# A change to a kernel

A Trainium2 kernel in raw Bass. Each change is traced through the code before it is run; then its result is given, and at the end why.

## The inputs

From the reference program:

~~~python
kernel_name = 'mk_seq_postln_d1_jaxref_r8_3449e5'
~~~

The reference program's inputs, by name, type and shape:

~~~text
L0_attn_x: float32 [2, 1024, 256]
L0_attn_Wq: float32 [256, 256]
L0_attn_Wk: float32 [256, 64]
L0_attn_Wv: float32 [256, 64]
L0_attn_Wo: float32 [256, 256]
L0_ffn_router_w: float32 [8, 256]
L0_ffn_gate_up_proj: float32 [8, 256, 1024]
L0_ffn_down_proj: float32 [8, 512, 256]
L0_ffn_shared_gate_w: float32 [256, 512]
L0_ffn_shared_up_w: float32 [256, 512]
L0_ffn_shared_down_w: float32 [512, 256]
~~~

## The kernel

This version passes the check below. Parts that the changes do not touch are left out, as marked.

~~~python
import concourse.bass as bass
from concourse import mybir
from contextlib import ExitStack
F32 = mybir.dt.float32
BF16 = mybir.dt.bfloat16
I32 = mybir.dt.int32
ALU = mybir.AluOpType
ACT = mybir.ActivationFunctionType
AX = mybir.AxisListType
P = 128
B, T, C = 2, 1024, 256
NTOK = B * T
NH, NG, D = 16, 4, 16
HG = NH // NG
NU = B * NG
E, H, I = 8, 256, 512
KC = C // P
NT = NTOK // P
CH = 512
NCH = NTOK // CH
TPC = CH // P
FC = I // P
NQ = T // P
M_ROWS, AL_ROWS = 3, 4
ROW0 = M_ROWS + AL_ROWS
Q_PART = (0, 0, 0, 1, 1, 2)
K_PART = (0, 1, 2, 0, 1, 0)
K_RUNS = ((0, 3), (3, 2), (5, 1))
TH0 = ROW0 + D * len(Q_PART)
SUBS = 32
TH = NQ * (P // SUBS - 1)
KROWS = TH0 + TH
assert KROWS <= P
SCALE = float(D) ** -0.5
EPS = 1e-5
MT = NTOK // P + E - 1
NZ = 4
VW = D + 1
VP = 32
STEP = 3
LOOPS = (NU - 2) // STEP
assert LOOPS * STEP == NU - 2
CF_ID, CF_SEL, CF_IOTA, CF_LE, CF_THR = 0, 128, 256, 264, 328
CF_J = CF_THR + NT
CF_TOK = CF_J + MT
CF_N = CF_TOK + NT
CB_ID, CB_MQK, CB_TRI, CB_ONE = 0, 128, 256, 384
CB_N = 512
def row_max_tiles():
    tiles = []
    for qi in range(NQ):
        w = min(qi + 1, 4) * P
        heads = [[0, 1, 2, 3]] if qi == 0 else [[0, 1], [2], [3]] if qi == 1 else [[h] for h in range(HG)]
        tiles += [(qi, hs[0], len(hs), 0, w, False) for hs in heads]
        if qi >= 4:
            w = (qi - 3) * P
            per = max(1, 4 * P // w) if w != 3 * P else 1
            tiles += [(qi, h, per, 4 * P, w, True) for h in range(0, HG, per)]
    return tiles
def prob_group(s):
    tiles = []
    for j in range(4):
        if s <= j:
            tiles.append((j, 0, j, s, s == 0, s == j))
        else:
            qi, i, at = NQ - 1 - j, s - j - 1, NQ - 2 - 2 * j
            kb = i if i < at else qi if i == at else i - 1
            tiles.append((j, 1, qi, kb, i == 0, s == GROUPS - 1))
    return sorted(tiles, key=lambda tile: tile[2] != tile[3])
def first_tiles(n):
    lots, i = len(JOBS) - FIRST_A, n - FIRST_A
    return range(i * (NA - 1) // lots, (i + 1) * (NA - 1) // lots)
JOBS = [(c, k) for c in (0, 1) for k in (0, 2)] + [(0, 1), (1, 1)] + [(c, k) for c in (2, 3) for k in (0, 2)] + [
    (2, 1), (3, 1)]
NJ = len(JOBS)
UNIT0_JOBS = 4
FIRST_A = 8
A_TILES = row_max_tiles()
NA = len(A_TILES) + 1
GROUPS = 9
SB = 3
LEAD, AHEAD = 2, 14
LONG, SHORT = "SMSMSMWMSM", "SMSMSMWMS"
ORDER = (SHORT, LONG) * 4 + (SHORT,)
assert NA % 2 == 0 and GROUPS % STEP == 0 and sum(o.count("M") for o in ORDER) == NA
def max_index(u, t, last=False):
    if t == NA - 1:
        return u * NA + NA - 1 if last else (u + 1) * NA + LEAD - 1
    if isinstance(u, int) and u == 0:
        return t
    return u * NA + (t - 1 if t < LEAD else t)
def max_stream(u):
    own = [(u, t) for t in range(NA - 1)]
    if u == 0:
        return own
    return own[:LEAD] + [(u - 1, NA - 1)] + own[LEAD:] + ([(u, NA - 1)] if u == NU - 1 else [])
def layer(nc, x_d, xT_d, wq_d, wk_d, wv_d, wo_d, rt_d, gu_d, dn_d, sg_d, su_d, sd_d, cf_d, cb_d, al_d, one_d, zero_d, thq_d, thk_d,
          out_d):
    with ExitStack() as ctx:
        def sb(name, shape, dt=F32):
            return ctx.enter_context(nc.sbuf_tensor(name, shape, dt))
        def sem(name):
            return ctx.enter_context(nc.semaphore(name))
        qparts_d = nc.dram_tensor("qparts", [3, NU * HG * D, T], BF16, kind="Internal").ap()
        kparts_d = nc.dram_tensor("kparts", [3, NU * D, T], BF16, kind="Internal").ap()
        yT_d = nc.dram_tensor("yT", [2, 4, VP, B * NH, P], F32, kind="Internal").ap()
        rden_d = nc.dram_tensor("rden", [B, 2, 4, NH, P], F32, kind="Internal").ap()
        xs_d = nc.dram_tensor("xs", [MT * P, C + 1], F32, kind="Internal").ap()
        acc_d = nc.dram_tensor("acc", [NTOK + NZ, C], F32, kind="Internal").ap()
        ps = ctx.enter_context(nc.psum_tensor("ps", [P, 8, 512], F32))
# ... lines 111 to 113 left out
        Q6 = [qk16[:, i * HG * T:(i + 1) * HG * T].rearrange("p (h t) -> p h t", h=HG) for i in range(STEP)]
        k_at = STEP * HG * T
        K6 = [qk16[:, k_at + i * T:k_at + (i + 1) * T] for i in range(STEP)]
# ... lines 117 to 121 left out
        probs = sb("probs", [P, 3 * 4, 512])
# ... lines 123 to 134 left out
        cb = sb("cb", [P, CB_N], BF16)
# ... lines 136 to 150 left out
        xsT = [tmp[:, 3584 + i * 256:3584 + (i + 1) * 256].rearrange("p (k t) -> p k t", k=KC) for i in range(2)]
        z = [rows[:, i, 0:C] for i in range(NZ)]
        mx0 = sb("mx0", [P, HG, NQ])
        mx1 = sb("mx1", [P, HG, 4])
        mrest = sb("mrest", [P, HG * NQ])
        mparts = sb("mparts", [P, 3, HG * NQ], BF16)
        mrow = sb("mrow", [3 * HG * NQ, P], BF16)
# ... lines 158 to 162 left out
        lg = sb("lg", [P, NT, E])
        top = sb("top", [P, NT])
        eq = sb("eq", [P, NT, E])
        first = sb("first", [P, NT])
        oh = sb("oh", [P, NT, E])
        oh16 = sb("oh16", [P, NT, E], BF16)
        score = sb("score", [P, NT])
# ... lines 170 to 177 left out
        after = sb("after", [P, MT, E])
# ... lines 179 to 186 left out
        def hidden_part(c, f):
            return hT0 if f == 0 and c % 2 else hT[:, f, :]
        id16 = cb[:, CB_ID:CB_ID + P]
        mask_qk = cb[:, CB_MQK:CB_MQK + P]
        tri = cb[:, CB_TRI:CB_TRI + P]
        ones = cb[:, CB_ONE:CB_ONE + P]
        s_wq, s_w0, s_x, s_wo, s_wsh, s_wgu, s_wdn = (
# ... lines 194 to 200 left out
        s_vinit, s_vs = sem("s_vinit"), sem("s_vs")
        s_aps, s_amax, s_split, s_mparts, s_mrow = (
            sem(n) for n in ("s_aps", "s_amax", "s_split", "s_mparts", "s_mrow"))
        s_st, s_exp, s_mask, s_pv, s_yev = (sem(n) for n in ("s_st", "s_exp", "s_mask", "s_pv", "s_yev"))
        s_yst = [sem(f"s_yst{i}") for i in range(2)]
        s_den, s_rd, s_rds = sem("s_den"), sem("s_rd"), sem("s_rds")
        s_ch = [sem(f"s_ch{i}") for i in range(NCH)]
# ... lines 208 to 222 left out
        S_QK = 16 * (2 + len(Q_PART) + len(K_RUNS))
        def a_bank(u, t):
            if u == 0 and t < NA - 1:
                return t % 3
            return (0, 1, 7)[max_index(u, t, u == NU - 1) % 3]
        block = ctx.enter_context(nc.Block())
        @block.sync
        def _(sp):
            def wait_for(sem, value):
                sp.wait_ge(sem, value)
                sp.sem_inc(s_seen, 1)
            def load_unit(u, i):
                load_unit_head(u, i)
                load_unit_q(u, i)
                load_unit_k(u, i)
            def load_unit_head(u, i):
                sp.dma_start(Q6[i][0:M_ROWS, :, :].rearrange("p h t -> p (h t)"), zero_d).then_inc(s_qk[i], 16)
                sp.dma_start(K6[i][M_ROWS:ROW0, :], al_d[bass.ds(u * AL_ROWS, AL_ROWS), :]).then_inc(s_qk[i], 16)
            def load_unit_q(u, i):
                for s, part in enumerate(Q_PART):
                    r = ROW0 + s * D
                    sp.dma_start(Q6[i][r:r + D, :, :], qparts_d[part, bass.ds(u * HG * D, HG * D), :]
                                 .rearrange("(h d) t -> d h t", h=HG)).then_inc(s_qk[i], 16)
            def load_unit_k(u, i):
                for s, n in K_RUNS:
                    r = ROW0 + s * D
                    sp.dma_start(K6[i][r:r + n * D, :], kparts_d[0:n, bass.ds(u * D, D), :]).then_inc(s_qk[i], 16)
            def store_y(u, bank):
                wait_for(s_yev, u * 2 + (bank + 1 + 2))
                sp.dma_start(yT_d[bank].rearrange("j d h t -> (j d) h t")[:, bass.ds(u * HG, HG), :],
                             yU[:, bank, :].rearrange("p (h t) -> p h t", h=HG)).then_inc(s_yst[bank], 16)
            def max_rows(u, i, last=False):
                sp.wait_ge(s_amax, max_index(u, NA - 1, last) + 1)
                n = HG * NQ
                for p in range(3):
                    sp.dma_start(Q6[i][p:p + 1, :, :].rearrange("o h t -> o (h t)")
                                 .rearrange("o (a b) -> o a b", a=n),
                                 mrow[p * n:(p + 1) * n, :]).then_inc(s_mrow, 16)
            def load_den(b):
                sp.dma_start(den[:, b * P:(b + 1) * P],
                             yT_d[:, :, D, b * NH:(b + 1) * NH, :].rearrange("a j h t -> (a j) h t")
                             ).then_inc(s_den, 16)
            def store_rden(b):
                sp.wait_ge(s_rd, b + 1)
                sp.dma_start(rden_d[b].rearrange("a j h t -> (a j h) t"),
                             den[:, b * P:(b + 1) * P]).then_inc(s_rds, 16)
                sp.wait_ge(s_rds, 16 * (b + 1))
            def load_yT(c):
                b, n = c // 2, D // KC
                for kc in range(KC):
                    for j in range(TPC):
                        sp.dma_start(yTc[c % 3][:, kc, j * P:(j + 1) * P],
                                     yT_d[c % 2, j, kc * n:(kc + 1) * n, b * NH:(b + 1) * NH, :]
                                     ).then_inc(s_ch[c], 16)
            def load_rden(c):
                sp.dma_start(rdc[c % 2].rearrange("h (j t) -> h j t", j=TPC),
                             rden_d[c // 2, c % 2].rearrange("j h t -> h j t")).then_inc(s_ch[c], 16)
            def step(u, k, last=False, more=True):
                if more:
                    sp.wait_ge(s_pv, u * GROUPS + 3)
                    load_unit(u + 2, (k + 2) % STEP)
                store_y(u, 0)
                if not last:
                    max_rows(u + 1, (k + 1) % STEP, isinstance(u, int) and u == NU - 2)
                store_y(u, 1)
            def load_x(c):
                sp.dma_start(xTc[:, c], xT_d[:, c * CH:(c + 1) * CH].rearrange("(k p) t -> p k t", p=P)
                             ).then_inc(s_xT[c], 16)
# ... lines 291 to 354 left out
            def load_tile(j, k):
                sp.dma_start(xs[k], xs_d[bass.ds(j * P, P), :]).then_inc(s_xs[k], 16)
# ... lines 357 to 373 left out
        def _(pe):
# ... lines 375 to 386 left out
            def values(c):
                pe.wait_ge(s_vT, c + 1)
                if c >= 1:
                    pe.wait_ge(s_vev, c)
                for t in range(TPC):
                    mm = pe.transpose(ps[:, 3, t * NG * D:(t + 1) * NG * D], vT[:, t * P:(t + 1) * P],
                                      cf[NG * D:P, CF_ID + NG * D:CF_ID + P])
                mm.then_inc(s_vps, 1)
            def max_tile(u, k, t):
                bank = a_bank(u, t)
                i = max_index(u, t, u == NU - 1)
                if i >= 3:
                    pe.wait_ge(s_amax, i - 2)
                if t == NA - 1:
                    pe.wait_ge(s_mparts, u + 1)
                    pe.transpose(ps[0:3 * HG * NQ, bank, 0:P // 2].bitcast(BF16),
                                 mparts[:, :, :].rearrange("p a b -> p (a b)"), id16).then_inc(s_aps, 1)
                    return
                qi, h0, nh, k0, w, _ = A_TILES[t]
                diag = qi * P - k0
                for i in range(nh):
                    q = Q6[k][0:KROWS, h0 + i, qi * P:(qi + 1) * P]
                    o = ps[:, bank, i * w:(i + 1) * w]
                    masked = diag < w
                    mm = pe.matmul(o, q, K6[k][0:KROWS, k0:k0 + w], start=True, stop=not masked)
                    if masked:
                        mm = pe.matmul(o[:, diag:diag + P], id16, mask_qk, start=False, stop=True)
                mm.then_inc(s_aps, 1)
            def score(u, s, p):
                k, i = u % STEP, u * (4 * GROUPS) + 4 * s + p
                _, _, qi, kb, _, _ = prob_group(s)[p]
                if s == 0 and p == 0:
                    pe.wait_ge(s_mrow, u * 48 + 48)
                    pe.wait_ge(s_vs, u + 1)
                pe.wait_ge(s_exp, i + 1)
                o = ps[:, 4 + i % SB, :]
                pe.matmul(o, K6[k][0:KROWS, kb * P:(kb + 1) * P], Q6[k][0:KROWS, :, qi * P:(qi + 1) * P],
                          start=True, stop=True).then_inc(s_st, 1)
            def weigh(u, s):
                pe.wait_ge(s_exp, u * (4 * GROUPS) + 4 * s + 4 + SB)
                if s <= 1:
                    pe.wait_ge(s_yev, u * 2 + s + 1)
                if s < GROUPS - 1:
                    pe.wait_ge(s_mask, u * (GROUPS - 1) + s + 1)
                for p, (j, bank, _, kb, begins, ends) in enumerate(prob_group(s)):
                    mm = pe.matmul(ps[32 * j:32 * j + VP, 2 + bank, :], Vs[:, u % STEP, kb, :],
                                   probs[:, 4 * (s % 3) + p, :], start=begins, stop=ends, skip_group_check=True)
                mm.then_inc(s_pv, 1)
            def some(todo, n):
                for v, t in todo[:n]:
                    if t == 0:
                        pe.wait_ge(s_qk[v % STEP], S_QK * (v // STEP + 1))
                    max_tile(v, v % STEP, t)
                del todo[:n]
            def step(u):
                todo = max_stream(u + 1)[AHEAD:] if u + 1 < NU else []
                if u + 2 < NU:
                    todo += max_stream(u + 2)[:AHEAD]
                for s in range(1, GROUPS + 1):
                    at = 0
                    for c in ORDER[s - 1]:
                        if c == "M":
                            some(todo, 1)
                        elif c == "W":
                            weigh(u, s - 1)
                        elif s < GROUPS or u + 1 < NU:
                            score(u + s // GROUPS, s % GROUPS, at)
                            at += 1
                assert not todo
# ... lines 456 to 474 left out
            def spread(c):
                pe.wait_ge(s_ch[c], 16 * (KC * TPC + 1))
                if c >= 2:
                    pe.wait_ge(s_yn, c - 1)
                pe.matmul(ps[:, c % 2, :], sel, rdc[c % 2], start=True, stop=True).then_inc(s_rb, 1)
# ... lines 480 to 506 left out
            def gate_up(n):
                c, f = n // FC, n % FC
                if n >= 2:
                    pe.wait_ge(s_h, n - 1)
                for w, bank, done in ((wsg, 0, s_g), (wsu, 1, s_u)):
                    for kc in range(KC):
                        mm = pe.matmul(ps[:, bank + 2 * (n % 2), :], w[:, kc, f * P:(f + 1) * P],
                                       x1T[:, kc, c * CH:(c + 1) * CH], start=kc == 0, stop=kc == KC - 1)
                    mm.then_inc(done, 1)
# ... lines 516 to 525 left out
            def rows_T(j):
                k = j % 2
                pe.wait_ge(s_xs[k], (j // 2 + 1) * 16)
                if j >= 1:
                    pe.wait_ge(s_ete, j)
                for kc in range(KC):
                    mm = pe.transpose(ps[:, 6, kc * P:(kc + 1) * P], xs[k][:, kc * P:(kc + 1) * P], idf)
                mm.then_inc(s_et, 1)
# ... lines 534 to 586 left out
            def hidden_T(j):
                k = j % 2
                pe.wait_ge(s_eh, j + 1)
                if j >= 2:
                    pe.wait_ge(s_ehe, j - 1)
                for f in range(FC):
                    mm = pe.transpose(ps[:, 4 + k, f * P:(f + 1) * P], eh[k][:, f * P:(f + 1) * P], idf)
                mm.then_inc(s_eht, 1)
            def expert_down(j):
                pe.wait_ge(s_ehe, j + 1)
                if j >= 1:
                    pe.wait_ge(s_z, j)
                for f in range(FC):
                    mm = pe.matmul(ps[:, 7, 0:H], ehT[j % 2][:, f, :],
                                   wdn[:, bass.ds(experts[j] * (FC * H) + f * H, H)],
                                   start=f == 0, stop=f == FC - 1)
                mm.then_inc(s_ed, 1)
# ... lines 604 to 615 left out
        def _(act):
            def put_values(c):
                act.wait_ge(s_vps, c + 1)
                b = c // 2
                for t in range(TPC):
                    kb = (c % 2) * TPC + t
                    ins = act.activation(V_all[:, b * NG:(b + 1) * NG, kb, 0:D],
                                         ps[:, 3, t * NG * D:(t + 1) * NG * D].rearrange("p (g d) -> p g d", g=NG),
                                         ACT.Copy)
                ins.then_inc(s_vev, 1)
            later_loads = [(x_all[:], x_d, s_x), (wo[:], wo_d, s_wo), (rt[:], rt_d, s_wo), (wsg[:], sg_d, s_wsh),
                           (wsu[:], su_d, s_wsh), (wsd[:], sd_d, s_wsh)]
            for n in range(NJ):
                c, k = JOBS[n]
                m = P if k < 2 else NG * D
                act.wait_ge(s_prj, n + 1)
                if n >= 3:
                    act.wait_ge(s_pw[n % 3], 16 * (n // 3))
                act.activation(parts0[n % 3][0:m, 0, :], ps[0:m, 4 + n % 4, :], ACT.Copy).then_inc(s_ph, 1)
                i = 2 * (n - FIRST_A - 1)
                for dst, src, done in later_loads[i:i + 2] if i >= 0 else []:
                    act.dma_start(dst, src.rearrange("(k p) n -> p k n", p=P)).then_inc(done, 16)
                if k == 2:
                    if c >= 1:
                        act.wait_ge(s_vps, c)
                    act.activation(vT, ps[NG * D:P, 4 + n % 4, :], ACT.Copy).then_inc(s_vT, 1)
                if n and JOBS[n - 1][1] == 2:
                    put_values(JOBS[n - 1][0])
            def weights(u, s):
                for p in range(4):
                    act.wait_ge(s_st, u * (4 * GROUPS) + 4 * s + p + 1)
                    if p == 0:
                        act.wait_ge(s_pv, u * GROUPS + s + 1)
                    act.activation(probs[:, 4 * (s % 3) + p, :], ps[:, 4 + (4 * s + p) % SB, :], ACT.Exp, scale=SCALE
                                   ).then_inc(s_exp, 1)
            def step(u, last=False):
                for s in range(1, GROUPS):
                    weights(u, s)
                    if s == 4:
                        act.wait_ge(s_pv, u * GROUPS + 4 + 3)
                        act.wait_ge(s_yst[0], u * 16 + 16)
                        act.activation(yU[:, 0, :], ps[:, 2, :], ACT.Copy).then_inc(s_yev, 1)
                if not last:
                    weights(u + 1, 0)
                act.wait_ge(s_pv, u * GROUPS + GROUPS + 3)
                act.wait_ge(s_yst[1], u * 16 + 16)
                act.activation(yU[:, 1, :], ps[:, 3, :], ACT.Copy).then_inc(s_yev, 1)
            weights(0, 0)
            with act.Fori(0, LOOPS, 1) as it:
                for k in range(STEP):
                    step(it * STEP + k)
            for u in range(LOOPS * STEP, NU):
                step(u, last=u == NU - 1)
            for c in range(NCH):
                for kc in range(KC):
                    act.wait_ge(s_tp, KC * c + kc + 1)
                    act.activation(x1T[:, kc, c * CH:(c + 1) * CH], ps[:, 4 + kc, :], ACT.Copy).then_inc(s_x1T, 1)
            act.wait_ge(s_rt, 2)
            act.activation(score[:], top[:], ACT.Exp, scale=-1.0).then_inc(s_ez, 1)
            for n in range(NCH * FC):
                act.wait_ge(s_g, n + 1)
# ... lines 677 to 679 left out
            def rows_T(j):
                k = j % 2
                act.wait_ge(s_et, j + 1)
                if j >= 2:
                    act.wait_ge(s_eu, j - 1)
                act.activation(xsT[k].rearrange("p k t -> p (k t)"), ps[:, 6, 0:C], ACT.Copy).then_inc(s_ete, 1)
                act.activation(tok[:, j:j + 1], xs[k][:, C:C + 1], ACT.Copy).then_inc(s_tok, 1)
            def silu(j):
                k = j % 2
                act.wait_ge(s_eg, j + 1)
                if j >= 2:
                    act.wait_ge(s_eh, j - 1)
                act.activation(esG[k], ps[:, 2 * k, :], ACT.Silu).then_inc(s_es, 1)
            def hidden_T(j):
                k = j % 2
                act.wait_ge(s_eht, j + 1)
                if j >= 2:
                    act.wait_ge(s_ed, j - 1)
                act.activation(ehT[k].rearrange("p f t -> p (f t)"), ps[:, 4 + k, :], ACT.Copy).then_inc(s_ehe, 1)
# ... lines 699 to 707 left out
        @block.vector
        def _(dve):
            def reduce_tile(u, t):
                qi, h0, nh, k0, w, second = A_TILES[t]
                dve.wait_ge(s_aps, max_index(u, t) + 1)
                o = mx1[:, h0:h0 + nh, qi - 4] if second else mx0[:, h0:h0 + nh, qi]
                dve.tensor_reduce(o, ps[:, a_bank(u, t), 0:nh * w].rearrange("p (h w) -> p h w", h=nh), AX.X,
                                  ALU.max).then_inc(s_amax, 1)
            for n in range(NJ):
                m = P if JOBS[n][1] < 2 else NG * D
# ... lines 718 to 722 left out
                dve.wait_ge(s_pr, n + 1)
                dve.tensor_copy(md, rest).then_inc(s_pm, 1)
                if n >= FIRST_A:
                    for t in first_tiles(n):
                        reduce_tile(0, t)
            dve.wait_ge(s_vev, NCH)
            dve.memset(credit[:, 0:1], 0.0).then_inc(s_exp, SB)
            dve.memset(credit[:, 1:2], 0.0).then_inc(s_pv, 3)
            dve.memset(credit[:, 2:3], 0.0).then_inc(s_yev, 2)
            dve.memset(credit[:, 3:4], 0.0).then_inc(s_yst[0], 16)
            dve.memset(credit[:, 4:5], 0.0).then_inc(s_yst[1], 16)
            def split_max(u):
                dve.wait_ge(s_amax, max_index(u, NA - 2) + 1)
                dve.tensor_tensor(mx0[:, :, 4:NQ], mx0[:, :, 4:NQ], mx1[:], ALU.max).then_inc(s_split, 1)
                dve.wait_ge(s_split, u * 4 + 1)
                m = mx0[:, :, :].rearrange("p h q -> p (h q)")
                dve.tensor_scalar(mparts[:, 0, :], m, -1.0, None, ALU.mult).then_inc(s_split, 1)
                dve.wait_ge(s_split, u * 4 + 2)
                dve.scalar_tensor_tensor(mrest[:], m, -1.0, mparts[:, 0, :], ALU.mult, ALU.subtract
                                         ).then_inc(s_split, 1)
                dve.wait_ge(s_split, u * 4 + 3)
                dve.tensor_copy(mparts[:, 1, :], mrest[:]).then_inc(s_split, 1)
                dve.wait_ge(s_split, u * 4 + 4)
                dve.tensor_tensor(mparts[:, 2, :], mrest[:], mparts[:, 1, :], ALU.subtract).then_inc(s_mparts, 1)
            def turned_max(u):
                dve.wait_ge(s_aps, max_index(u, NA - 1, u == NU - 1) + 1)
                if u > 0:
                    dve.wait_ge(s_mrow, u * 48)
                dve.tensor_copy(mrow[:], ps[0:3 * HG * NQ, a_bank(u, NA - 1), 0:P // 2].bitcast(BF16)
                                ).then_inc(s_amax, 1)
            split_max(0)
            for u in range(1, NU):
                for v, t in max_stream(u):
                    if t == NA - 1:
                        turned_max(v)
                    else:
                        reduce_tile(v, t)
                        if t == NA - 2:
                            split_max(v)
            def invert(b):
                dve.wait_ge(s_den, 16 * (b + 1))
                dve.reciprocal(den[:, b * P:(b + 1) * P], den[:, b * P:(b + 1) * P]).then_inc(s_rd, 1)
            invert(0)
            def normalise(c):
                dve.wait_ge(s_rb, c + 1)
                dve.tensor_tensor(yTc[c % 3], yTc[c % 3], ps[:, c % 2:c % 2 + 1, :].broadcast_to([P, KC, CH]), ALU.mult
                                  ).then_inc(s_yn, 1)
            def residual(c):
                for n in range(c * TPC, (c + 1) * TPC):
                    dve.wait_ge(s_op, n + 1)
                    dve.tensor_tensor(x_all[:, n, :], ps[:, 2 + n % 2, 0:C], x_all[:, n, :], ALU.add).then_inc(s_res, 1)
                    dve.wait_ge(s_res, n + 1)
                    dve.bn_stats(bst[:, n, :], x_all[:, n, :]).then_inc(s_bn, 1)
                for i, n in enumerate(range(c * TPC, (c + 1) * TPC)):
                    dve.wait_ge(s_bn, 2 * TPC * c + i + 1)
                    dve.bn_aggr(mv[:, n, :], bst[:, n, :]).then_inc(s_bn, 1)
            def scale_rows(c):
                for n in range(c * TPC, (c + 1) * TPC):
                    ins = dve.tensor_scalar(x_all[:, n, :], x_all[:, n, :], mv[:, n, 0:1], rstd[:, n:n + 1],
                                            ALU.subtract, ALU.mult)
                return ins
# ... lines 784 to 796 left out
            def chain(ins):
                count[0] += 1
                ins.then_inc(s_rt, 1)
                dve.wait_ge(s_rt, count[0])
            def over_e(ap):
                return ap.rearrange("p (n o) -> p n o", o=1).broadcast_to([P, NT, E])
# ... lines 803 to 814 left out
            def hidden(n):
                c, f = n // FC, n % FC
                dve.wait_ge(s_sg, n + 1)
                dve.wait_ge(s_u, n + 1)
                if f == 0 and c >= 2:
                    dve.wait_ge(s_dn, TPC * (c - 1))
                elif f >= 1 and c >= 1:
                    dve.wait_ge(s_dn, TPC * c)
                dve.tensor_tensor(hidden_part(c, f), sG[n % 2], ps[:, 2 * (n % 2) + 1, :], ALU.mult).then_inc(s_h, 1)
# ... lines 824 to 859 left out
            def hidden_rows(j):
                k = j % 2
                dve.wait_ge(s_es, j + 1)
                dve.wait_ge(s_eu, j + 1)
                if j >= 2:
                    dve.wait_ge(s_eht, j - 1)
                dve.tensor_tensor(eh[k], esG[k], ps[:, 2 * k + 1, :], ALU.mult).then_inc(s_eh, 1)
            def add_rows(j):
                k = j % NZ
                dve.wait_ge(s_ed, j + 1)
                dve.wait_ge(s_zin[k], (j // NZ + 1) * 16)
                dve.tensor_tensor(z[k], ps[:, 7, 0:H], z[k], ALU.add).then_inc(s_z, 1)
                dve.wait_ge(s_z, j + 1)
                dve.bn_stats(zst[k][:], z[k]).then_inc(s_zst, 1)
                dve.wait_ge(s_zst, j + 1)
                dve.bn_aggr(zmv[k][:], zst[k][:]).then_inc(s_zmv, 1)
            def finish(j):
                k = j % NZ
                dve.wait_ge(s_zmv, j + 1)
                dve.wait_ge(s_zrs, 2 * j + 2)
                dve.tensor_scalar(z[k], z[k], zmv[k][:, 0:1], zrs[k][:], ALU.subtract, ALU.mult).then_inc(s_fin, 1)
# ... lines 881 to 889 left out
        def _(pool):
            pool.memset(V_all[:, :, :, D:VW], 1.0).then_inc(s_vinit, 1)
            pool.memset(Vs[:], 0.0).then_inc(s_vinit, 1)
            pool.memset(rows[:, :, 0:C], 0.0).then_inc(s_zero, 1)
            for i in range(NZ):
                pool.memset(rows[:, i::NZ, C:C + 1], float(NTOK + i)).then_inc(s_zero, 1)
            pool.memset(half[:], -0.5).then_inc(s_half, 1)
            for n in range(NJ):
                m = P if JOBS[n][1] < 2 else NG * D
                pool.wait_ge(s_pm, n + 1)
                pool.tensor_tensor(parts0[n % 3][0:m, 2, :], rest0[n % 3][0:m, :], parts0[n % 3][0:m, 1, :],
                                   ALU.subtract).then_inc(s_pl, 1)
            pool.wait_ge(s_vinit, 2)
            pool.wait_ge(s_vev, NCH)
            def values(u, k):
                pool.tensor_copy(Vs[:, k, :, 0:VW], V_all[:, bass.ds(u, 1), :, :].rearrange("p o n d -> p (o n) d")
                                 ).then_inc(s_vs, 1)
            for u in range(2):
                values(u, u)
            def load_gate_up(e):
                pool.dma_start(wgu[:, e * KC * 2 * I:(e + 1) * KC * 2 * I].rearrange("p (k n) -> p k n", k=KC),
                               gu_d[e].rearrange("(k p) n -> p k n", p=P)).then_inc(s_wgu, 16)
            def zero_slots():
                pool.wait_ge(s_zero, 1 + NZ)
                xs_t = xs_d.rearrange("(n p) c -> p n c", p=P)
                pool.dma_start(xs_t[:, 0:NT, :], rows[:]).then_inc(s_zf, 16)
                pool.dma_start(xs_t[:, NT:MT, :], rows[:, 0:MT - NT, :]).then_inc(s_zf, 16)
                pool.dma_start(acc_d[NTOK:NTOK + NZ, :], rows[0:NZ, 0, 0:C]).then_inc(s_zf, 16)
            zero = pool.to_reg(0.0)
            def mask_probs(u, s):
                pool.wait_ge(s_exp, u * (4 * GROUPS) + 4 * s + 1 + SB)
                tile = probs[:, 4 * (s % 3), :].rearrange("p (h t) -> p h t", h=HG)
                pool.affine_select(tile, tile, [[0, HG], [1, P]], ALU.is_ge, zero, base=0, channel_multiplier=-1
                                   ).then_inc(s_mask, 1)
            for u in range(NU):
                for s in range(GROUPS - 1):
                    mask_probs(u, s)
                    if s == 1 and u + 2 < NU:
                        pool.wait_ge(s_pv, u * GROUPS + 3)
                        values(u + 2, (u + 2) % STEP)
                    if s == 3 and u == 1:
                        zero_slots()
                    if s in (3, 5) and 2 <= u < NU - 2:
                        load_gate_up(2 * u - 4 + s // 5)
            def inverse_root(c, done, value, out_sem, n_out):
                v = slice(c * TPC, (c + 1) * TPC)
                pool.wait_ge(done, value)
                pool.tensor_scalar(rstd[:, v], mv[:, v, 1], EPS, None, ALU.add).then_inc(s_half, 1)
                pool.wait_ge(s_half, n_out)
                pool.tensor_tensor(rstd[:, v], rstd[:, v], half[:, v], ALU.pow).then_inc(out_sem, 1)
# ... lines 940 to 954 left out
            def fetch(j):
                pool.wait_ge(s_tok, j + 1)
                if j >= NZ:
                    pool.wait_ge(s_out[j % NZ], (j // NZ) * 16)
                pool.indirect_dma_start(z[j % NZ], None, acc_d, bass.IndirectOffsetOnAxis(ap=tok[:, j:j + 1], axis=0)
                                        ).then_inc(s_zin[j % NZ], 16)
            def spread_of(j):
                k = j % NZ
                pool.wait_ge(s_zmv, j + 1)
                pool.tensor_scalar(zrs[k][:], zmv[k][:, 1:2], EPS, None, ALU.add).then_inc(s_zrs, 1)
                pool.wait_ge(s_zrs, 2 * j + 1)
                pool.tensor_tensor(zrs[k][:], zrs[k][:], half[:, 0:1], ALU.pow).then_inc(s_zrs, 1)
            def store(j):
                pool.wait_ge(s_fin, j + 1)
                pool.indirect_dma_start(out_d, bass.IndirectOffsetOnAxis(ap=tok[:, j:j + 1], axis=0), z[j % NZ], None
                                        ).then_inc(s_out[j % NZ], 16)
# ... lines 971 to 979 left out
def constants():
# ... lines 981 to 987 left out
    cf[:, CF_LE:CF_LE + E * E] = (np.arange(E)[None, :] <= np.arange(E)[:, None]).ravel()
    cf[:, CF_J:CF_J + MT] = np.arange(MT)
    cf[:, CF_TOK:CF_TOK + NT] = np.arange(NT)[None, :] * P + np.arange(P)[:, None]
    big = -3e38
    a = np.arange(P)
    cb = np.zeros((P, CB_N), np.float32)
    cb[:, CB_ID:CB_ID + P] = np.eye(P)
    cb[:, CB_MQK:CB_MQK + P] = np.where(a[None, :] > a[:, None], big, 0)
    cb[:, CB_TRI:CB_TRI + P] = a[:, None] < a[None, :]
    cb[:, CB_ONE:CB_ONE + P] = 1
    cb = cb.astype(bf16)
    base = 2.0 ** (-2.0 ** -1)
# ... lines 1000 to 1007 left out
    zero = np.zeros((M_ROWS, HG * T), bf16)
    at = np.array([t for t in range(T) if t % P and t % SUBS == 0])
    thk = (np.arange(T)[None, :] >= at[:, None]).astype(bf16)
    thq = np.tile(np.where(np.arange(T)[None, :] < at[:, None], -1e37, 0), (1, HG)).astype(bf16)
    return {"cf": cf, "cb": cb, "al": al, "one": one, "zero": zero, "thq": thq, "thk": thk}
def kernel(L0_attn_x, L0_attn_Wq, L0_attn_Wk, L0_attn_Wv, L0_attn_Wo, L0_ffn_router_w, L0_ffn_gate_up_proj,
# ... lines 1014 to 1027 left out
    aps = [nc.dram_tensor(f"in_{n}", a.shape, mybir.dt.from_np(a.dtype), kind="ExternalInput").ap()
           for n, a in arrays.items()]
    out = nc.dram_tensor("out", (NTOK + NZ, C), F32, kind="ExternalOutput").ap()
# ... lines 1031 to 1034 left out
~~~

## The check

Each version is built for the chip and then run in the instruction-level simulator with its race detector on. The run must end, and the outputs must be finite and agree with the reference within bounds. A version can fail by a data race, a semaphore race, a deadlock, NaN or inf, wrong values, a read of memory that it has not written, or a refusal by the build. The simulator fills memory that was never written with NaN and refuses most reads of bytes that still belong to an earlier tile. The race detector takes semaphore waits and drains, with what follows from them, as order. Queue order serves between TensorE's matmuls and transposes, except in the row-tile case below; on another engine it does not order a compute instruction's write after an earlier compute instruction's read, whatever the distance. It also counts as data races, when nothing orders them, two engines on one PSUM bank and 32-partition quadrant, reads included; two matmuls from different row tiles of one tiling mode into one bank and quadrant; and two Pool instructions in which different Q7 cores both read or both write the same 16 partitions, the cores being counted from each operand's start partition. A wait on an engine's compute instruction covers its earlier compute instructions. Most reads of SBUF or PSUM bytes last written under another tensor's name are refused, padding included.

## Change 1, to the kernel above

~~~diff
--- before.py
+++ after.py
@@ -44,19 +44,23 @@
 CF_J = CF_THR + NT
 CF_TOK = CF_J + MT
 CF_N = CF_TOK + NT
-CB_ID, CB_MQK, CB_TRI, CB_ONE = 0, 128, 256, 384
-CB_N = 512
+CB_ID, CB_TRI, CB_ONE = 0, 128, 256
+CB_N = 384
 def row_max_tiles():
-    tiles = []
+    beside = []
+    for qi in range(1, NQ):
+        w = min(qi, 4) * P
+        per = 4 * P // w if w != 3 * P else 1
+        beside += [(qi, h, per, 0, w, LEFT) for h in range(0, HG, per)]
+        if qi > 4:
+            w = (qi - 4) * P
+            per = 4 * P // w if w != 3 * P else 1
+            beside += [(qi, h, per, 4 * P, w, RIGHT) for h in range(0, HG, per)]
+    tiles, n = [], len(beside) - 1
     for qi in range(NQ):
-        w = min(qi + 1, 4) * P
-        heads = [[0, 1, 2, 3]] if qi == 0 else [[0, 1], [2], [3]] if qi == 1 else [[h] for h in range(HG)]
-        tiles += [(qi, hs[0], len(hs), 0, w, False) for hs in heads]
-        if qi >= 4:
-            w = (qi - 3) * P
-            per = max(1, 4 * P // w) if w != 3 * P else 1
-            tiles += [(qi, h, per, 4 * P, w, True) for h in range(0, HG, per)]
-    return tiles
+        tiles.append((qi, 0, HG, qi * P, P, DIAG))
+        tiles += beside[n * qi // NQ:n * (qi + 1) // NQ]
+    return tiles + beside[n:]
 def prob_group(s):
     tiles = []
     for j in range(4):
@@ -70,19 +74,23 @@
 def first_tiles(n):
     lots, i = len(JOBS) - FIRST_A, n - FIRST_A
     return range(i * (NA - 1) // lots, (i + 1) * (NA - 1) // lots)
+LEFT, RIGHT, DIAG = range(3)
 JOBS = [(c, k) for c in (0, 1) for k in (0, 2)] + [(0, 1), (1, 1)] + [(c, k) for c in (2, 3) for k in (0, 2)] + [
     (2, 1), (3, 1)]
 NJ = len(JOBS)
 UNIT0_JOBS = 4
 FIRST_A = 8
+LEAD, AHEAD = 2, 14
+BEHIND, ND = 4, 2
 A_TILES = row_max_tiles()
 NA = len(A_TILES) + 1
+BESIDE = NA - 1 - NQ
+LEAD_BESIDE = sum(tile[5] != DIAG for tile in A_TILES[:LEAD])
 GROUPS = 9
 SB = 3
-LEAD, AHEAD = 2, 14
 LONG, SHORT = "SMSMSMWMSM", "SMSMSMWMS"
-ORDER = (SHORT, LONG) * 4 + (SHORT,)
-assert NA % 2 == 0 and GROUPS % STEP == 0 and sum(o.count("M") for o in ORDER) == NA
+ORDER = (SHORT, LONG) * 4 + ("SMSMSMWS",)
+assert GROUPS % STEP == 0 and sum(o.count("M") for o in ORDER) == NA
 def max_index(u, t, last=False):
     if t == NA - 1:
         return u * NA + NA - 1 if last else (u + 1) * NA + LEAD - 1
@@ -94,6 +102,24 @@
     if u == 0:
         return own
     return own[:LEAD] + [(u - 1, NA - 1)] + own[LEAD:] + ([(u, NA - 1)] if u == NU - 1 else [])
+def is_diag(t):
+    return t < NA - 1 and A_TILES[t][5] == DIAG
+def reduce_order(u):
+    own, late = max_stream(u), []
+    out = []
+    for at, (v, t) in enumerate(own):
+        if is_diag(t):
+            late.append((at + BEHIND, (v, t)))
+        else:
+            out.append((v, t))
+        while late and late[0][0] <= at:
+            out.append(late.pop(0)[1])
+    assert not late
+    return out
+FREED_BY_ACT = [is_diag(t) for u in range(NU) for _, t in max_stream(u)]
+def freed(i):
+    n = sum(FREED_BY_ACT[:i + 1])
+    return i + 1 - n, n
 def layer(nc, x_d, xT_d, wq_d, wk_d, wv_d, wo_d, rt_d, gu_d, dn_d, sg_d, su_d, sd_d, cf_d, cb_d, al_d, one_d, zero_d, thq_d, thk_d,
           out_d):
     with ExitStack() as ctx:
@@ -151,7 +177,8 @@
         xsT = [tmp[:, 3584 + i * 256:3584 + (i + 1) * 256].rearrange("p (k t) -> p k t", k=KC) for i in range(2)]
         z = [rows[:, i, 0:C] for i in range(NZ)]
         mx0 = sb("mx0", [P, HG, NQ])
-        mx1 = sb("mx1", [P, HG, 4])
+        mx1 = sb("mx1", [P, HG, 3])
+        dg = [sb(f"dg{i}", [P, HG * P])[:, :] for i in range(ND)]
         mrest = sb("mrest", [P, HG * NQ])
         mparts = sb("mparts", [P, 3, HG * NQ], BF16)
         mrow = sb("mrow", [3 * HG * NQ, P], BF16)
@@ -163,6 +190,7 @@
         lg = sb("lg", [P, NT, E])
         top = sb("top", [P, NT])
         eq = sb("eq", [P, NT, E])
+        mxd, mxs = eq[:, 0:HG, :], eq[:, HG:2 * HG, :]
         first = sb("first", [P, NT])
         oh = sb("oh", [P, NT, E])
         oh16 = sb("oh16", [P, NT, E], BF16)
@@ -187,7 +215,6 @@
         def hidden_part(c, f):
             return hT0 if f == 0 and c % 2 else hT[:, f, :]
         id16 = cb[:, CB_ID:CB_ID + P]
-        mask_qk = cb[:, CB_MQK:CB_MQK + P]
         tri = cb[:, CB_TRI:CB_TRI + P]
         ones = cb[:, CB_ONE:CB_ONE + P]
         s_wq, s_w0, s_x, s_wo, s_wsh, s_wgu, s_wdn = (
@@ -201,6 +228,7 @@
         s_vinit, s_vs = sem("s_vinit"), sem("s_vs")
         s_aps, s_amax, s_split, s_mparts, s_mrow = (
             sem(n) for n in ("s_aps", "s_amax", "s_split", "s_mparts", "s_mrow"))
+        s_dcopy, s_dcut, s_dmax = (sem(n) for n in ("s_dcopy", "s_dcut", "s_dmax"))
         s_st, s_exp, s_mask, s_pv, s_yev = (sem(n) for n in ("s_st", "s_exp", "s_mask", "s_pv", "s_yev"))
         s_yst = [sem(f"s_yst{i}") for i in range(2)]
         s_den, s_rd, s_rds = sem("s_den"), sem("s_rd"), sem("s_rds")
@@ -225,6 +253,8 @@
             if u == 0 and t < NA - 1:
                 return t % 3
             return (0, 1, 7)[max_index(u, t, u == NU - 1) % 3]
+        def turn_count(u, last=False):
+            return NU * BESIDE + NU if last else (u + 1) * BESIDE + u + 1 + LEAD_BESIDE
         block = ctx.enter_context(nc.Block())
         @block.sync
         def _(sp):
@@ -252,7 +282,7 @@
                 sp.dma_start(yT_d[bank].rearrange("j d h t -> (j d) h t")[:, bass.ds(u * HG, HG), :],
                              yU[:, bank, :].rearrange("p (h t) -> p h t", h=HG)).then_inc(s_yst[bank], 16)
             def max_rows(u, i, last=False):
-                sp.wait_ge(s_amax, max_index(u, NA - 1, last) + 1)
+                sp.wait_ge(s_amax, turn_count(u, last))
                 n = HG * NQ
                 for p in range(3):
                     sp.dma_start(Q6[i][p:p + 1, :, :].rearrange("o h t -> o (h t)")
@@ -396,21 +426,20 @@
                 bank = a_bank(u, t)
                 i = max_index(u, t, u == NU - 1)
                 if i >= 3:
-                    pe.wait_ge(s_amax, i - 2)
+                    beside, diag = freed(i - 3)
+                    if FREED_BY_ACT[i - 3]:
+                        pe.wait_ge(s_dcopy, diag)
+                    else:
+                        pe.wait_ge(s_amax, beside)
                 if t == NA - 1:
                     pe.wait_ge(s_mparts, u + 1)
                     pe.transpose(ps[0:3 * HG * NQ, bank, 0:P // 2].bitcast(BF16),
                                  mparts[:, :, :].rearrange("p a b -> p (a b)"), id16).then_inc(s_aps, 1)
                     return
                 qi, h0, nh, k0, w, _ = A_TILES[t]
-                diag = qi * P - k0
                 for i in range(nh):
-                    q = Q6[k][0:KROWS, h0 + i, qi * P:(qi + 1) * P]
-                    o = ps[:, bank, i * w:(i + 1) * w]
-                    masked = diag < w
-                    mm = pe.matmul(o, q, K6[k][0:KROWS, k0:k0 + w], start=True, stop=not masked)
-                    if masked:
-                        mm = pe.matmul(o[:, diag:diag + P], id16, mask_qk, start=False, stop=True)
+                    mm = pe.matmul(ps[:, bank, i * w:(i + 1) * w], Q6[k][0:KROWS, h0 + i, qi * P:(qi + 1) * P],
+                                   K6[k][0:KROWS, k0:k0 + w], start=True, stop=True)
                 mm.then_inc(s_aps, 1)
             def score(u, s, p):
                 k, i = u % STEP, u * (4 * GROUPS) + 4 * s + p
@@ -623,6 +652,12 @@
                                          ps[:, 3, t * NG * D:(t + 1) * NG * D].rearrange("p (g d) -> p g d", g=NG),
                                          ACT.Copy)
                 ins.then_inc(s_vev, 1)
+            def copy_diag(u, t, bank):
+                n = NQ * u + A_TILES[t][0]
+                act.wait_ge(s_aps, max_index(u, t) + 1)
+                if A_TILES[t][0] >= ND or not (isinstance(u, int) and u == 0):
+                    act.wait_ge(s_dmax, n - (ND - 1))
+                act.activation(dg[A_TILES[t][0] % ND], ps[:, bank, :], ACT.Copy).then_inc(s_dcopy, 1)
             later_loads = [(x_all[:], x_d, s_x), (wo[:], wo_d, s_wo), (rt[:], rt_d, s_wo), (wsg[:], sg_d, s_wsh),
                            (wsu[:], su_d, s_wsh), (wsd[:], sd_d, s_wsh)]
             for n in range(NJ):
@@ -641,31 +676,50 @@
                     act.activation(vT, ps[NG * D:P, 4 + n % 4, :], ACT.Copy).then_inc(s_vT, 1)
                 if n and JOBS[n - 1][1] == 2:
                     put_values(JOBS[n - 1][0])
-            def weights(u, s):
-                for p in range(4):
-                    act.wait_ge(s_st, u * (4 * GROUPS) + 4 * s + p + 1)
-                    if p == 0:
-                        act.wait_ge(s_pv, u * GROUPS + s + 1)
-                    act.activation(probs[:, 4 * (s % 3) + p, :], ps[:, 4 + (4 * s + p) % SB, :], ACT.Exp, scale=SCALE
-                                   ).then_inc(s_exp, 1)
-            def step(u, last=False):
-                for s in range(1, GROUPS):
-                    weights(u, s)
+                if n > FIRST_A:
+                    for t in first_tiles(n - 1):
+                        if is_diag(t):
+                            copy_diag(0, t, a_bank(0, t))
+            for t in first_tiles(NJ - 1):
+                if is_diag(t):
+                    copy_diag(0, t, a_bank(0, t))
+            for v, t in max_stream(1)[:AHEAD]:
+                if is_diag(t):
+                    copy_diag(v, t, a_bank(v, t))
+            def weight(u, s, p):
+                act.wait_ge(s_st, u * (4 * GROUPS) + 4 * s + p + 1)
+                if p == 0:
+                    act.wait_ge(s_pv, u * GROUPS + s + 1)
+                act.activation(probs[:, 4 * (s % 3) + p, :], ps[:, 4 + (4 * s + p) % SB, :], ACT.Exp, scale=SCALE
+                               ).then_inc(s_exp, 1)
+            def step(u, like):
+                todo = max_stream(like + 1)[AHEAD:] if like + 1 < NU else []
+                if like + 2 < NU:
+                    todo += max_stream(like + 2)[:AHEAD]
+                for s in range(1, GROUPS + 1):
+                    at = 0
+                    for c in ORDER[s - 1]:
+                        if c == "M" and todo:
+                            v, t = todo.pop(0)
+                            if is_diag(t):
+                                copy_diag(u + v - like, t, a_bank(v, t))
+                        elif c == "S" and (s < GROUPS or like + 1 < NU):
+                            weight(u + s // GROUPS, s % GROUPS, at)
+                            at += 1
                     if s == 4:
                         act.wait_ge(s_pv, u * GROUPS + 4 + 3)
                         act.wait_ge(s_yst[0], u * 16 + 16)
                         act.activation(yU[:, 0, :], ps[:, 2, :], ACT.Copy).then_inc(s_yev, 1)
-                if not last:
-                    weights(u + 1, 0)
                 act.wait_ge(s_pv, u * GROUPS + GROUPS + 3)
                 act.wait_ge(s_yst[1], u * 16 + 16)
                 act.activation(yU[:, 1, :], ps[:, 3, :], ACT.Copy).then_inc(s_yev, 1)
-            weights(0, 0)
+            for p in range(4):
+                weight(0, 0, p)
             with act.Fori(0, LOOPS, 1) as it:
                 for k in range(STEP):
-                    step(it * STEP + k)
+                    step(it * STEP + k, k)
             for u in range(LOOPS * STEP, NU):
-                step(u, last=u == NU - 1)
+                step(u, u)
             for c in range(NCH):
                 for kc in range(KC):
                     act.wait_ge(s_tp, KC * c + kc + 1)
@@ -708,9 +762,14 @@
         @block.vector
         def _(dve):
             def reduce_tile(u, t):
-                qi, h0, nh, k0, w, second = A_TILES[t]
+                qi, h0, nh, k0, w, kind = A_TILES[t]
+                if kind == DIAG:
+                    dve.wait_ge(s_dcut, NQ * u + qi + 1)
+                    dve.tensor_reduce(mxd[:, :, qi], dg[qi % ND].rearrange("p (h w) -> p h w", h=HG), AX.X, ALU.max
+                                      ).then_inc(s_dmax, 1)
+                    return
                 dve.wait_ge(s_aps, max_index(u, t) + 1)
-                o = mx1[:, h0:h0 + nh, qi - 4] if second else mx0[:, h0:h0 + nh, qi]
+                o = mx1[:, h0:h0 + nh, qi - 5] if kind == RIGHT else mx0[:, h0:h0 + nh, qi]
                 dve.tensor_reduce(o, ps[:, a_bank(u, t), 0:nh * w].rearrange("p (h w) -> p h w", h=nh), AX.X,
                                   ALU.max).then_inc(s_amax, 1)
             for n in range(NJ):
@@ -723,8 +782,8 @@
                 dve.wait_ge(s_pr, n + 1)
                 dve.tensor_copy(md, rest).then_inc(s_pm, 1)
                 if n >= FIRST_A:
-                    for t in first_tiles(n):
-                        reduce_tile(0, t)
+                    for i in first_tiles(n):
+                        reduce_tile(*reduce_order(0)[i])
             dve.wait_ge(s_vev, NCH)
             dve.memset(credit[:, 0:1], 0.0).then_inc(s_exp, SB)
             dve.memset(credit[:, 1:2], 0.0).then_inc(s_pv, 3)
@@ -732,17 +791,20 @@
             dve.memset(credit[:, 3:4], 0.0).then_inc(s_yst[0], 16)
             dve.memset(credit[:, 4:5], 0.0).then_inc(s_yst[1], 16)
             def split_max(u):
-                dve.wait_ge(s_amax, max_index(u, NA - 2) + 1)
-                dve.tensor_tensor(mx0[:, :, 4:NQ], mx0[:, :, 4:NQ], mx1[:], ALU.max).then_inc(s_split, 1)
-                dve.wait_ge(s_split, u * 4 + 1)
-                m = mx0[:, :, :].rearrange("p h q -> p (h q)")
+                dve.wait_ge(s_amax, freed(max_index(u, NA - 2))[0])
+                dve.tensor_tensor(mx0[:, :, 5:NQ], mx0[:, :, 5:NQ], mx1[:], ALU.max).then_inc(s_split, 1)
+                dve.wait_ge(s_split, u * 5 + 1)
+                dve.wait_ge(s_dmax, (u + 1) * NQ)
+                dve.tensor_tensor(mxs, mx0[:], mxd, ALU.max).then_inc(s_split, 1)
+                dve.wait_ge(s_split, u * 5 + 2)
+                m = mxs.rearrange("p h q -> p (h q)")
                 dve.tensor_scalar(mparts[:, 0, :], m, -1.0, None, ALU.mult).then_inc(s_split, 1)
-                dve.wait_ge(s_split, u * 4 + 2)
+                dve.wait_ge(s_split, u * 5 + 3)
                 dve.scalar_tensor_tensor(mrest[:], m, -1.0, mparts[:, 0, :], ALU.mult, ALU.subtract
                                          ).then_inc(s_split, 1)
-                dve.wait_ge(s_split, u * 4 + 3)
+                dve.wait_ge(s_split, u * 5 + 4)
                 dve.tensor_copy(mparts[:, 1, :], mrest[:]).then_inc(s_split, 1)
-                dve.wait_ge(s_split, u * 4 + 4)
+                dve.wait_ge(s_split, u * 5 + 5)
                 dve.tensor_tensor(mparts[:, 2, :], mrest[:], mparts[:, 1, :], ALU.subtract).then_inc(s_mparts, 1)
             def turned_max(u):
                 dve.wait_ge(s_aps, max_index(u, NA - 1, u == NU - 1) + 1)
@@ -750,15 +812,16 @@
                     dve.wait_ge(s_mrow, u * 48)
                 dve.tensor_copy(mrow[:], ps[0:3 * HG * NQ, a_bank(u, NA - 1), 0:P // 2].bitcast(BF16)
                                 ).then_inc(s_amax, 1)
+            dve.wait_ge(s_vinit, 3)
             split_max(0)
             for u in range(1, NU):
-                for v, t in max_stream(u):
+                for i, (v, t) in enumerate(reduce_order(u)):
                     if t == NA - 1:
                         turned_max(v)
                     else:
                         reduce_tile(v, t)
-                        if t == NA - 2:
-                            split_max(v)
+                    if i == NA - 1:
+                        split_max(u)
             def invert(b):
                 dve.wait_ge(s_den, 16 * (b + 1))
                 dve.reciprocal(den[:, b * P:(b + 1) * P], den[:, b * P:(b + 1) * P]).then_inc(s_rd, 1)
@@ -890,16 +953,31 @@
         def _(pool):
             pool.memset(V_all[:, :, :, D:VW], 1.0).then_inc(s_vinit, 1)
             pool.memset(Vs[:], 0.0).then_inc(s_vinit, 1)
+            pool.memset(mx0[:, :, 0:1], -3e38).then_inc(s_vinit, 1)
             pool.memset(rows[:, :, 0:C], 0.0).then_inc(s_zero, 1)
             for i in range(NZ):
                 pool.memset(rows[:, i::NZ, C:C + 1], float(NTOK + i)).then_inc(s_zero, 1)
             pool.memset(half[:], -0.5).then_inc(s_half, 1)
+            zero, least = pool.to_reg(0.0), pool.to_reg(-3e38)
+            def cut_diag(u, t):
+                n = NQ * u + A_TILES[t][0]
+                pool.wait_ge(s_dcopy, n + 1)
+                tile = dg[n % ND].rearrange("p (h w) -> p h w", h=HG)
+                pool.affine_select(tile, tile, [[0, HG], [-1, P]], ALU.is_ge, least, base=0, channel_multiplier=1
+                                   ).then_inc(s_dcut, 1)
             for n in range(NJ):
                 m = P if JOBS[n][1] < 2 else NG * D
                 pool.wait_ge(s_pm, n + 1)
                 pool.tensor_tensor(parts0[n % 3][0:m, 2, :], rest0[n % 3][0:m, :], parts0[n % 3][0:m, 1, :],
                                    ALU.subtract).then_inc(s_pl, 1)
-            pool.wait_ge(s_vinit, 2)
+                if n > FIRST_A:
+                    for t in first_tiles(n - 1):
+                        if is_diag(t):
+                            cut_diag(0, t)
+            for t in first_tiles(NJ - 1):
+                if is_diag(t):
+                    cut_diag(0, t)
+            pool.wait_ge(s_vinit, 3)
             pool.wait_ge(s_vev, NCH)
             def values(u, k):
                 pool.tensor_copy(Vs[:, k, :, 0:VW], V_all[:, bass.ds(u, 1), :, :].rearrange("p o n d -> p (o n) d")
@@ -915,22 +993,37 @@
                 pool.dma_start(xs_t[:, 0:NT, :], rows[:]).then_inc(s_zf, 16)
                 pool.dma_start(xs_t[:, NT:MT, :], rows[:, 0:MT - NT, :]).then_inc(s_zf, 16)
                 pool.dma_start(acc_d[NTOK:NTOK + NZ, :], rows[0:NZ, 0, 0:C]).then_inc(s_zf, 16)
-            zero = pool.to_reg(0.0)
             def mask_probs(u, s):
                 pool.wait_ge(s_exp, u * (4 * GROUPS) + 4 * s + 1 + SB)
                 tile = probs[:, 4 * (s % 3), :].rearrange("p (h t) -> p h t", h=HG)
                 pool.affine_select(tile, tile, [[0, HG], [1, P]], ALU.is_ge, zero, base=0, channel_multiplier=-1
                                    ).then_inc(s_mask, 1)
+            for v, t in max_stream(1)[:AHEAD]:
+                if is_diag(t):
+                    cut_diag(v, t)
+            mask_probs(0, 0)
             for u in range(NU):
-                for s in range(GROUPS - 1):
-                    mask_probs(u, s)
-                    if s == 1 and u + 2 < NU:
+                todo = max_stream(u + 1)[AHEAD:] if u + 1 < NU else []
+                if u + 2 < NU:
+                    todo += max_stream(u + 2)[:AHEAD]
+                for s in range(1, GROUPS + 1):
+                    at = 0
+                    for c in ORDER[s - 1]:
+                        if c == "M" and todo:
+                            v, t = todo.pop(0)
+                            if is_diag(t):
+                                cut_diag(v, t)
+                        elif c == "S" and (s < GROUPS or u + 1 < NU):
+                            if at == 0 and s != GROUPS - 1:
+                                mask_probs(u + s // GROUPS, s % GROUPS)
+                            at += 1
+                    if s == 2 and u + 2 < NU:
                         pool.wait_ge(s_pv, u * GROUPS + 3)
                         values(u + 2, (u + 2) % STEP)
-                    if s == 3 and u == 1:
+                    if s == 4 and u == 1:
                         zero_slots()
-                    if s in (3, 5) and 2 <= u < NU - 2:
-                        load_gate_up(2 * u - 4 + s // 5)
+                    if s in (4, 6) and 2 <= u < NU - 2:
+                        load_gate_up(2 * u - 4 + s // 6)
             def inverse_root(c, done, value, out_sem, n_out):
                 v = slice(c * TPC, (c + 1) * TPC)
                 pool.wait_ge(done, value)
@@ -988,11 +1081,9 @@
     cf[:, CF_LE:CF_LE + E * E] = (np.arange(E)[None, :] <= np.arange(E)[:, None]).ravel()
     cf[:, CF_J:CF_J + MT] = np.arange(MT)
     cf[:, CF_TOK:CF_TOK + NT] = np.arange(NT)[None, :] * P + np.arange(P)[:, None]
-    big = -3e38
     a = np.arange(P)
     cb = np.zeros((P, CB_N), np.float32)
     cb[:, CB_ID:CB_ID + P] = np.eye(P)
-    cb[:, CB_MQK:CB_MQK + P] = np.where(a[None, :] > a[:, None], big, 0)
     cb[:, CB_TRI:CB_TRI + P] = a[:, None] < a[None, :]
     cb[:, CB_ONE:CB_ONE + P] = 1
     cb = cb.astype(bf16)
~~~

### Trace

1. The diff, hunk by hunk.
- Constants: CB_MQK goes and CB_N becomes 384. `row_max_tiles` is rewritten into DIAG, LEFT and RIGHT tiles.
- New counts: BEHIND=4, ND=2, BESIDE and LEAD_BESIDE. The last ORDER entry changes.
- New helpers: `is_diag`, `reduce_order`, `FREED_BY_ACT`, `freed`.
- Buffers: mx1 has 3 columns, dg0 and dg1 are new, and mxd and mxs are views of eq. `mask_qk` goes.
- Semaphores: s_dcopy, s_dcut and s_dmax are new, and `turn_count` replaces the s_amax value in `max_rows`.
- PE: `max_tile` waits on s_dcopy or s_amax, and the mask matmul goes.
- ACT: `copy_diag` is added in the jobs loop and in `step`; `weights` becomes `weight`.
- DVE: diagonal tiles reduce from dg, in `reduce_order`; `split_max` takes five s_split counts.
- Pool: mx0 column 0 memset, `cut_diag` in the jobs loop and unit loop, and `mask_probs` rescheduled.

2. Tile counts. beside has 1 (qi=1), 2, 4, 4, 5, 6 and 8 entries, so 30. With 8 DIAG tiles, 38 tiles result and NA=39. ORDER's M count is 4·(4+5)+3=39, so the assertion holds. With n=29 the cuts are 0, 3, 7, 10, 14, 18, 21, 25, 29, so the diagonals sit at t=0, 4, 9, 13, 18, 23, 27 and 32.

3. Are stream indices and s_amax counts consistent? Unit 0 fills indices 0..37. Unit 1 starts at 39-1=38, its t=1 is 39, turn 0 is 40 and t=2 is 41. `turn_count(0)` = 30+0+1+1 = 32: 30 beside tiles, one turn, and the single beside tile of unit 1's LEAD. The last is 8·30+8=248, which matches 240 beside tiles and 8 turns. `reduce_order` keeps non-diagonal tiles in stream order, so s_amax still identifies them.

4. Do banks agree inside ACT's loop, where the tile comes from `like` and not the real unit? 39 is a multiple of 3, so `(0, 1, 7)[max_index % 3]` depends on t only. `like + 1` is at least 1, which avoids the unit-0 rule. Those banks match.

5. dg reuse. `act.wait_ge(s_dmax, n - (ND - 1))` for n=8u+qi asks that diagonal n-2 was reduced. NQ is even, so n%2 equals qi%2 and the slot is the same one. Pool waits `s_dcopy >= n+1`, and DVE waits `s_dcut >= n+1`. The data chain for one tile is therefore ACT copy, Pool cut, DVE reduce.

6. mx0, mxd and mxs. mx0 column 0 is written by Pool under s_vinit, and DVE waits 3 before `split_max(0)`. Columns 1..7 come from LEFT tiles; RIGHT's `qi - 5` spans 0..2, which fits mx1. The reads of mx0 and mxd end at s_split `u*5+2`, which DVE waits for before the next unit's writes, so no overwrite race shows there. The select keeps p - w >= 0, that is key at or below query, the same triangle as the removed mask.

7. Now the first trip through the jobs loop, where the three engines meet. NJ=12 and FIRST_A=8, so `lots`=4, and with NA-1=38 the ranges are `first_tiles(8)`=0..8, `first_tiles(9)`=9..18, `first_tiles(10)`=19..27, `first_tiles(11)`=28..37.

8. DVE's order for unit 0. In `reduce_order(0)`, at=0 puts (0,0) in `late` with due position 4. At 1, 2, 3 the tiles t=1, 2, 3 go to `out`. At 4, t=4 joins `late` with due 8, then `while late and late[0][0] <= at` emits t=0. So `out` begins t1, t2, t3, t0, t5, t6, t7, t8, t4. All nine lie in `first_tiles(8)`.

9. DVE at n=8 issues `dve.tensor_copy(md, rest).then_inc(s_pm, 1)`, which brings s_pm to 9. It then runs `reduce_tile(*reduce_order(0)[i])` for i=0..8. At i=3 this is `reduce_tile(0, 0)`, kind DIAG, with `dve.wait_ge(s_dcut, NQ * u + qi + 1)`, that is s_dcut >= 1. At i=8 it is t=4, with s_dcut >= 2.

10. Who raises s_dcut? Only `cut_diag` on Pool. In Pool's jobs loop the calls stand under `if n > FIRST_A: for t in first_tiles(n - 1)`. The first call is thus in trip n=9, for t=0. That trip opens with `pool.wait_ge(s_pm, n + 1)`, that is s_pm >= 10.

11. Who raises s_pm to 10? DVE's `tensor_copy(md, rest)` of trip n=9, one increment per job. DVE reaches trip 9 only after finishing trip 8's reduces, and i=3 of those waits for s_dcut >= 1. The cycle is:
- DVE trip 8 waits for `cut_diag(0, 0)`.
- Pool trip 9 waits for s_pm >= 10 before that cut.
- s_pm stays at 9 until DVE leaves trip 8.

12. Can a left-out line break it? Lines 718 to 722 stand in DVE's job trip and are not printed. Pool's trip n reads `parts0[n % 3][0:m, 1, :]`, the middle part of job n, after s_pm >= n+1, and the printed `tensor_copy(md, rest)` is that trip's s_pm increment. An extra hidden s_pm increment would release Pool before the middle part existed in the passing version, so it is not to be expected. The engines keep each instruction stream in order past a wait, so neither queue can jump ahead. The cycle does not depend on where PE places its tiles, which is in the left-out part.

13. Does ACT matter to the cycle? ACT copies t=0 in its trip 9, needing s_prj >= 10. Even if that copy is done, Pool is still held at s_pm. Should PE issue the tiles of `first_tiles(8)` before job 9, t=3 would wait s_dcopy >= 1 and a second cycle would appear; that order is not printed and is not needed.

14. The former DVE trip 8 needed only s_aps for its reduces, with no Pool work from a later trip. BEHIND=4 delays a diagonal within the stream, but the DVE lots follow trip n while Pool's cuts follow trip n+1.

15. Remaining places, briefly. Unit-loop counters for `weight` and `mask_probs` match ORDER: each string has four S, and the s=8 group is skipped by `s != GROUPS - 1`. Removing `weights(0, 0)` is replaced by four `weight(0, 0, p)`.

16. Weighing: the counting, banks and buffers hold together, but the jobs phase contains a closed wait cycle between DVE and Pool that every schedule meets, before any output is produced. The forecast is a deadlock: DVE held at s_dcut >= 1 in job 8, Pool held at s_pm >= 10 in job 9.

Verdict before the run: it deadlocks (chance of passing: 4 in 100).

### Result

The version deadlocked.

~~~text
DeadlockException: Deadlock detected!
simulate(): machine quiescent with 24 timeline(s) still parked — deadlock:
  core 0 I-111: parked on SemWait { wait: SyncWait { sync_type: semaphore, id: 115, ant_name: Some("s_pl"), wait_mode: sem_ge_imm, wait_value: Some(10), wait_reg: None }, receive_overhead_ns: 0 }
  core 0 I-4719: parked on SemWait { wait: SyncWait { sync_type: semaphore, id: 111, ant_name: Some("s_prj"), wait_mode: sem_ge_imm, wait_value: Some(11), wait_reg: None }, receive_overhead_ns: 4 }
  core 0 I-584: parked on SemWait { wait: SyncWait { sync_type: semaphore, id: 130, ant_name: Some("s_amax"), wait_mode: sem_ge_imm, wait_value: Some(4), wait_reg: None }, receive_overhead_ns: 29 }
  core 0 I-6042: parked on SemWait { wait: SyncWait { sync_type: semaphore, id: 135, ant_name: Some("s_dcut"), wait_mode: sem_ge_imm, wait_value: Some(1), wait_reg: None }, receive_overhead_ns: 7 }
[cut]
~~~

## Trying a fix

Step 11 found this cycle: the message's `s_dcut` >= 1 is DVE's wait in trip 8, and Pool cannot cut before trip 9. The parked `s_amax` >= 4 is PE's tile 8 waiting for t=5. DVE's lots must trail by one trip, as ACT's and Pool's do.

~~~diff
--- before.py
+++ after.py
@@ -782,7 +782,9 @@
                 dve.wait_ge(s_pr, n + 1)
                 dve.tensor_copy(md, rest).then_inc(s_pm, 1)
-                if n >= FIRST_A:
-                    for i in first_tiles(n):
+                if n > FIRST_A:
+                    for i in first_tiles(n - 1):
                         reduce_tile(*reduce_order(0)[i])
+            for i in first_tiles(NJ - 1):
+                reduce_tile(*reduce_order(0)[i])
             dve.wait_ge(s_vev, NCH)
             dve.memset(credit[:, 0:1], 0.0).then_inc(s_exp, SB)
~~~

DVE now raises `s_pm` to 10 before its first diagonal reduce, so Pool can pass trip 9 and cut t=0 and t=4. All 38 reduces remain, in the same order. The parked `s_prj` >= 11 shows that job 9's projection already precedes tile 8. The risk is PE's unprinted placement of `values(3)` and of the later lots, or a fault in the unit loop that the deadlock hid; the printed counts there agree. Chance of passing: 77 in 100.

The patched version passed the check.

The pass confirms that trailing DVE's lots by one job breaks the wait cycle; the patched version was not run on a chip. It cures the fault. It gives up reducing each lot in its own trip. The cause's "must trail" is too strong: by the printed waits, Pool's cuts of `first_tiles(n - 1)` could instead stand before its `s_pm` wait. The forecast left PE's unprinted order open, and the pass bears it out.

## Why change 1 failed

Two in-order queues must not each stop at a wait that only a later instruction of the other can satisfy. The rule comes from the code: an engine goes no further than an unmet wait. Before the change, DVE's reduces in the jobs loop waited for `s_aps` alone, so they waited for no Pool work of a later trip. A chip would hang too; the Trainium skill's page "Debugging Trainium Hangs" names unsatisfiable semaphore waits as a cause (not run).

The trace in hindsight. Steps 8 to 11 decided it, and the run bears them out. The lines shown of the message hold no `s_pm` wait; the parked `s_pl` >= 10 fits a Pool that has not done trip 9's subtract. Recounted: 30 beside tiles and 8 diagonals, NA 39; lots starting at 0, 9, 19, 28; `turn_count(0)` 32, last 248; t=0 fourth and t=4 ninth in DVE's order.

Step 12 rested on the left-out lines 718 to 722, arguing that no hidden `s_pm` increment is to be expected; the result agrees. Step 13 left open whether PE runs the first lot before job 9. ACT had passed its wait for the tenth `s_prj` increment, and PE stood at tile 8, past t=3, so that second cycle did not occur. The patched version passes with the PE, ACT and Pool parts unchanged.

To carry over. When a stage on another engine is put between a producer and a reducer inside a per-job loop, check that the new stage does not wait, before its work on a lot, for a semaphore count that the reducer raises only after it has reduced that lot.
